# A change to a kernel

A Trainium2 kernel in raw Bass. Each change is traced through the code before it is run; then its result is given, and at the end why.

## The inputs

From the reference program:

~~~python
kernel_name = 'mk_xattn_seq_d4_seqx_r8_4c3444'
~~~

The reference program's inputs, by name, type and shape:

~~~text
x: float32 [8, 128, 256]
ctx_2048: float32 [8, 128, 256]
mask_BxS2_ik0: int32 [8, 128]
mask_BxS2_bf1: bool [8, 128]
mask_Bx1x2048_bf1: bool [8, 1, 256]
L0_xattn_Wqkv0: float32 [3072, 128]
L0_xattn_Wqkv1: float32 [3072, 128]
L0_xattn_Winj0: float32 [3072, 128]
L0_xattn_Winj1: float32 [3072, 128]
L0_xattn_Wo: float32 [128, 1024]
L0_xattn_bo: float32 [128]
L0_xattn_r_w_bias: float32 [16, 64]
L1_xattn_q_w: float32 [256, 256]
L1_xattn_q_b: float32 [256]
L1_xattn_kv_w: float32 [256, 512]
L1_xattn_kv_b: float32 [512]
L1_xattn_out_w: float32 [256, 256]
L1_xattn_out_b: float32 [256]
L1_xattn_postnorm_w: float32 [256]
L1_xattn_mlp_w1: float32 [256, 1024]
L1_xattn_mlp_b1: float32 [1024]
L1_xattn_mlp_w2: float32 [1024, 256]
L1_xattn_mlp_b2: float32 [256]
L2_xattn_ln1_w: float32 [256]
L2_xattn_ln1_b: float32 [256]
L2_xattn_q_w: float32 [256, 256]
L2_xattn_q_b: float32 [256]
L2_xattn_k_w: float32 [256, 256]
L2_xattn_k_b: float32 [256]
L2_xattn_v_w: float32 [256, 256]
L2_xattn_v_b: float32 [256]
L2_xattn_cproj_w: float32 [256, 256]
L2_xattn_cproj_b: float32 [256]
L2_xattn_ln2_w: float32 [256]
L2_xattn_ln2_b: float32 [256]
L2_xattn_fc_w: float32 [256, 1024]
L2_xattn_fc_b: float32 [1024]
L2_xattn_proj_w: float32 [1024, 256]
L2_xattn_proj_b: float32 [256]
L3_xattn_Wq: float32 [128, 128]
L3_xattn_bq: float32 [128]
L3_xattn_Wk: float32 [128, 128]
L3_xattn_bk: float32 [128]
L3_xattn_Wv: float32 [128, 128]
L3_xattn_bv: float32 [128]
~~~

## The kernel

This version passes the check below. Parts that the changes do not touch are left out, as marked.

~~~python
from contextlib import ExitStack
import concourse.bass as bass
from concourse import mybir
from concourse.alu_op_type import AluOpType as ALU
F32 = mybir.dt.float32
BF16 = mybir.dt.bfloat16
I32 = mybir.dt.int32
U8 = mybir.dt.uint8
ACT = mybir.ActivationFunctionType
AX_X = mybir.AxisListType.X
P = 128
B = 8
D = 256
NH = 16
HG = 4
# ... lines 16 to 21 stand in the diff
for _name, _n in (("bo", 1), ("rwb", 8), ("qb1", 2), ("kb1", 2), ("b1", 8), ("qb2", 2), ("kb2", 2),
                  ("fcb", 8), ("bq", 1), ("bk", 1), ("pw", 2), ("ln1w", 2), ("ln1b", 2), ("ln2w", 2), ("ln2b", 2)):
    COLS[_name] = (sum(n for _, n in COLS.values()), _n)
NCOLS = sum(n for _, n in COLS.values())
ROWS = {}
for _name, _n in (("vb1", D), ("ob1", D), ("b2", D), ("vb2", D),
                  ("cb", D), ("pb", D), ("bv", P)):
    ROWS[_name] = (sum(n for _, n in ROWS.values()), _n)
NROWS = sum(n for _, n in ROWS.values())
STEPS = {0: 4, 1: 2, 2: 1, 3: 4}
SC_BASE = {0: 0, 1: 16, 2: 24, 3: 28}
SC_N = 44
PV_BASE = {0: 0, 1: 10, 2: 14, 3: 18}
PV_N = 20
MX_UNITS = [(L, g, u) for L in (0, 1) for g in range(NG) for u in [*range(STEPS[L]), "T"]]
MX_UNITS += [(2, 0, 0), (2, 1, 0), (2, 0, "T"), (2, 2, 0), (2, 3, 0), (2, 2, "T")]
MX_UNITS += [(3, g, u) for g in range(NG) for u in [*range(STEPS[3]), "T"]]
MX_N = len(MX_UNITS)
SHIFTS = [(L, g) for L, g, u in MX_UNITS if u == "T"]
SHIFT_N = len(SHIFTS)
N_MSK = 7
# ... lines 43 to 57 left out
def build(nc, z_in, ctxT_in, ctx_in, mask1, mask2, mask3, w0, wo, w1qk, w1v, w1o, w1a, w1b,
          w2qkv, w2o, w2a, w2b, w3, cols_in, rows_in, ident_in, hmask_in, sel_in, out):
    with ExitStack() as stack:
        def sb(name, shape, dt=F32):
            return stack.enter_context(nc.sbuf_tensor(name, shape, dt))
# ... lines 63 to 66 left out
        MX = [ps(f"MX{i}") for i in range(2)]
        SC = [ps(f"SC{i}") for i in range(2)]
        PV = [ps(f"PV{i}") for i in range(2)]
        GP = [ps(f"GP{i}") for i in range(2)]
# ... lines 71 to 85 left out
        sel = sb("sel", [P, 2 * HG, P], BF16)
        ones = sb("ones", [P, 64])
        stat0 = sb("stat0", [P, 20])
        work = sb("work", [P, 3 * HG * D])
        sel32 = work[:, 0:2 * HG * P].rearrange("p (h k) -> p h k", k=P)
        A0 = work[:, 0:8 * D].rearrange("p (c l) -> p c l", l=D)
        Q12 = work[:, 0:NH * P].rearrange("p (h l) -> p h l", l=P)
        Q3 = work[:].rearrange("p (h l) -> p h l", l=D)
        X, T, G = (work[:, 1024 * i:1024 * i + 1024] for i in range(3))
        zP = sb("zP", [P, D])
        uP = sb("uP", [P, D])
        zR = sb("zR", [P, D])
        uC = sb("uC", [P, D])
        hT = sb("hT", [P, 2, D])
        Q0 = sb("Q0", [P, NH, D])
        K0 = sb("K0", [P, 8, D])
        K0b = sb("K0b", [P, 2, 2, D], BF16)
        Qb = sb("Qb", [P, 2, HG, D], BF16)
# ... lines 104 to 109 stand in the diff
        x0, lat, junk, rec = (U3[:, i, :] for i in range(4))
        K1 = sb("K1", [P, 2, D])
        K1b = sb("K1b", [P, 2, D], BF16)
        V1 = sb("V1", [P, 2, NH, 32])
        K2 = sb("K2", [P, 2, P])
        K2b = sb("K2b", [P, 2, P], BF16)
        V2 = sb("V2", [P, NH, 32])
        K3 = sb("K3", [P, D])
        K3b = sb("K3b", [P, D], BF16)
        V3 = V1
        den = rec[:, 0:P]
        Ax = sb("Ax", [P, NG, P])
# ... lines 122 to 130 left out
        gate = sb("gate", [P, 2])
        half = sb("half", [P, 1])
        m1row = sb("m1row", [P, P], I32)
        m1col = sb("m1col", [P, 1], I32)
        m2row = sb("m2row", [P, P], U8)
        m2col = sb("m2col", [P, 1], U8)
        m3row = sb("m3row", [P, D], U8)
        m3col = sb("m3col", [P, 2], U8)
        b1row = sb("b1row", [P, D], BF16)
        b2row = sb("b2row", [P, P], BF16)
        b3row = sb("b3row", [P, D], BF16)
        bcol = sb("bcol", [P, 5])
# ... lines 143 to 155 left out
        ld_proj, ld_cols, ld_par, ld_rows, ld_wo, ld_w1, ld_w2, ld_w3, ld_mlp, ld_ctx, ld_res, ld_msk, ld_c3, st_u3, st_out = (
            sem(n) for n in ("ld_proj", "ld_cols", "ld_par", "ld_rows", "ld_wo", "ld_w1", "ld_w2", "ld_w3", "ld_mlp", "ld_ctx",
                             "ld_res", "ld_msk", "ld_c3", "st_u3", "st_out"))
        const_p, const_v = sem("const_p"), sem("const_v")
        mx_full = [sem(f"mx_full{i}") for i in range(2)]
        gp_full = [sem(f"gp_full{i}") for i in range(2)]
        sc_full, pv_done, den_done = sem("sc_full"), sem("pv_done"), sem("den_done")
        mx_done, nmT_ready, p_ready, ps_ready = (
            sem(n) for n in ("mx_done", "nmT_ready", "p_ready", "ps_ready"))
        (s_Q0, s_Qb, s_K0, s_V0, s_A0, s_x0, s_x0T, s_var0, s_pow0, s_latT, s_lat, s_hT, s_Qx, s_K1, s_K1b, s_V1, s_K2,
         s_K2b, s_V2, s_K3, s_K3b, s_v3, s_V3, s_Ax, s_U3) = (sem("s_" + n) for n in (
             "Q0", "Qb", "K0", "V0", "A0", "x0", "x0T", "var0", "pow0", "latT", "lat", "hT", "Qx", "K1", "K1b", "V1", "K2",
             "K2b", "V2", "K3", "K3b", "v3", "V3", "Ax", "U3"))
# ... lines 169 to 171 left out
        (s_msk, s_xm, s_nst, s_ninv, s_xn, s_v, s_std, s_o3) = (
            sem("s_" + n) for n in ("msk", "xm", "nst", "ninv", "xn", "v", "std", "o3"))
        v_step, p_step, f_step, v_apart, p_apart = (
            sem(n) for n in ("v_step", "p_step", "f_step", "v_apart", "p_apart"))
# ... lines 176 to 179 left out
        class Order:
# ... lines 181 to 185 left out
            def bank_taken(self, name):
                n = self.names.index(name) - 2
                if n < 0 and self.b is None:
# ... lines 189 to 191 left out
                else:
                    name = self.names[n]
                    k = (0 if self.b is None else self.b + 1) if name in PROJ else self.b
# ... lines 195 to 202 left out
        def mx_bank_taken(b, n):
# ... lines 204 to 207 left out
            return mx_done, SC_N * k + SC_BASE[L] + g * STEPS[L] + u + 1
# ... lines 209 to 217 left out
        def wait(eng, s, value):
            if isinstance(value, int) and value <= 0:
                return
            eng.wait_ge(s, value)
        class Apart:
            def __init__(self, eng, scratch, s, per_batch):
                self.eng, self.scratch, self.s, self.per_batch = eng, scratch, s, per_batch
            def begin(self, b):
                self.b, self.n = b, 0
            def wait(self, *waits):
                for s, v in waits:
                    wait(self.eng, s, v)
                wait(self.eng, self.s, self.b * self.per_batch + self.n)
                self.eng.tensor_tensor(self.scratch, half[:], half[:], ALU.add).then_inc(self.s, 1)
                self.n += 1
            def end(self):
                assert self.n == self.per_batch, self.n
        class Chain:
# ... lines 236 to 239 left out
            def step(self, instruction, apart=None):
                instruction.then_inc(self.s, 1)
                self.n += 1
                if apart is not None:
                    apart.wait((self.s, self.b * self.per_batch + self.n))
# ... lines 245 to 250 left out
        def unit_heads(L, g, u):
            if L in (0, 3):
                h = HG * g + 2 * (u // 2)
                return [h, h + 1], u % 2, D
            return list(range(HG * g, HG * g + HG)), u if L == 1 else 0, P
        def order_of_maxima(L):
            steps = STEPS[L]
            before = [[] for _ in range(NG * steps + 1)]
# ... lines 259 to 261 left out
            for _, g, u in (unit for unit in MX_UNITS if unit[0] == L):
                at = g * steps - 1 if u == "T" else g * steps + u - steps - 1
# ... lines 264 to 266 left out
        def early_maxima(n):
            units = order_of_maxima(0)[-1]
            if n is None:
# ... lines 270 to 280 left out
        def _(sp):
            def load_mlp(a, c):
                sp.dma_start(WA[:], a).then_inc(ld_mlp, 16)
                sp.dma_start(WB[:], c).then_inc(ld_mlp, 16)
            sp.dma_start(zP[:], z_in[0]).then_inc(ld_proj, 16)
            sp.dma_start(uP[:], ctx_in[0]).then_inc(ld_proj, 16)
            for i in range(6):
                sp.dma_start(W0[:, i], w0[i]).then_inc(ld_w0[i], 16)
                if i == 0:
                    sp.dma_start(cols[:], cols_in).then_inc(ld_cols, 16)
                if i == 2:
                    sp.dma_start(ident[:], ident_in).then_inc(ld_par, 16)
                    sp.dma_start(hmask[:], hmask_in).then_inc(ld_par, 16)
                    sp.dma_start(sel32, sel_in).then_inc(ld_par, 16)
            sp.dma_start(WO[:], wo).then_inc(ld_wo, 16)
            sp.dma_start(rows[:], rows_in.to_broadcast([P, NROWS])).then_inc(ld_rows, 16)
            for dst, src in ((W1QK, w1qk), (W1V, w1v), (W1O, w1o)):
                sp.dma_start(dst[:], src).then_inc(ld_w1, 16)
            load_mlp(w1a, w1b)
            for dst, src in ((W2QKV, w2qkv), (W2O, w2o)):
                sp.dma_start(dst[:], src).then_inc(ld_w2, 16)
            sp.dma_start(W3[:], w3).then_inc(ld_w3, 16)
            def store_batch(b):
                sp.wait_ge(s_o3, b + 1)
                sp.dma_start(out[b], C3[:, 3, :]).then_inc(st_out, 16)
            def body(b):
                wait(sp, s_V3, b)
                sp.dma_start(hT[:, :, 0:P], ctxT_in[b]).then_inc(ld_ctx, 16)
                sp.dma_start(uC[:], ctx_in[b]).then_inc(ld_ctx, 16)
# ... lines 310 to 318 stand in the diff
                    sp.dma_start(m3col[:, c:c + 1], mask3[b][:, c * P:c * P + P].rearrange("o p -> p o"))\
                        .then_inc(ld_msk, 16)
                if not is_last(b):
                    for s in (s_Q0, s_K0, s_V0):
                        sp.wait_ge(s, 4 * b + 4)
                    sp.dma_start(zP[:], z_in[b + 1]).then_inc(ld_proj, 16)
                    sp.dma_start(uP[:], ctx_in[b + 1]).then_inc(ld_proj, 16)
                if not is_first(b):
                    store_batch(b - 1)
                sp.wait_ge(s_x1, b + 1)
                load_mlp(w2a, w2b)
                if not is_last(b):
                    sp.wait_ge(s_x3, b + 1)
                    load_mlp(w1a, w1b)
                sp.wait_ge(s_U3, 2 * b + 2)
                sp.dma_start(scratch, U3[:]).then_inc(st_u3, 16)
                sp.wait_ge(st_u3, 16 * b + 16)
                for q in range(3):
                    for g in range(NG):
                        src = scratch.rearrange("(s r) g i -> g s r i", r=32)[g][:, 8 * q:8 * q + 8, :]
                        sp.dma_start(C3[32 * g:32 * g + 32, q, :], src).then_inc(ld_c3, 16)
            every_batch(sp, body)
            store_batch(B - 1)
            sp.wait_ge(st_out, 16 * B)
        @block.tensor
        def _(pe):
            def project(name, o, k):
# ... lines 346 to 351 left out
                if name[0] in "qk":
                    for c in range(2):
                        piece, at = divmod((2 * i + c + (8 if name[0] == "k" else 0)) * P, 512)
                        pe.wait_ge(ld_w0[piece], 16)
                        for s in range(2):
                            dst = GP[bank][:, c * D + s * P:c * D + s * P + P]
                            pe.matmul(dst, W0[:, piece, 2 * s, at:at + P], zP[:, s * P:s * P + P],
                                      start=True, stop=False)
                            mm = pe.matmul(dst, W0[:, piece, 2 * s + 1, at:at + P], uP[:, s * P:s * P + P],
                                           start=False, stop=True)
                else:
                    s, w = divmod(i, 2)
                    pe.wait_ge(ld_w0[4 + w], 16)
                    pe.matmul(GP[bank][:], zP[:, s * P:s * P + P], W0[:, 4 + w, 2 * s, :], start=True, stop=False)
# ... lines 366 to 372 stand in the diff
                    pe.wait_ge(s_Qb, 16 * b + 4 * L + g + 1)
                    if g == 0:
                        for s, v in ready:
                            pe.wait_ge(s, v)
                    if L == 0:
                        pe.wait_ge(s_K0, 4 * b + g + 1)
                def maxima(g, u):
# ... lines 380 to 390 stand in the diff
                        per = HG // steps
                        parts = [(HG * g + per * u + j, 0) for j in range(per)]
# ... lines 393 to 399 stand in the diff
                    rows_out = MX[n % 2][:].bitcast(BF16)
                    wait(pe, *mx_bank_taken(b, n))
                    pe.wait_ge(mx_done, SC_N * b + SC_BASE[L] + (g + (2 if L == 2 else 1)) * steps)
                    if L == 2:
                        mm = pe.transpose(rows_out[0:8, 0:P], nm[:, g // 2].rearrange("p s k -> p (s k)"), identb[:])
                    else:
                        for s in range(halves):
                            mm = pe.transpose(rows_out[0:4, s * P:s * P + P], nm[:, g % 2, s, :], identb[:])
                    mm.then_inc(mx_full[n % 2], 1)
                def make(g, u):
                    if u == "T":
                        shift_rows(g)
# ... lines 412 to 415 left out
                return make
            def attention(b, o, L, make, K, Qf, V, v_ready, between=None, beside=None, amid=None):
                steps = STEPS[L]
                def scores(g, u):
                    n = SC_BASE[L] + g * steps + u
                    heads, kc, w = unit_heads(L, g, u)
                    wait(pe, p_ready, SC_N * b + n - 1)
                    if u == 0:
                        pe.wait_ge(nmT_ready, shifts(b, L, g))
                    for j, h in enumerate(heads):
                        dst = SC[n % 2][:, j * w:j * w + w]
                        which, shift = (sel[:, h % 8, :], g // 2) if L == 2 else (sel[:, h % HG, :], g % 2)
                        pe.matmul(dst, which, nmT[:, shift, 0:w], start=(j == 0), stop=False, skip_group_check=True)
                    pe.matmul(SC[n % 2][:].rearrange("p (h l) -> p h l", l=w), K(heads[0])[:, kc * P:kc * P + P],
                              Qf(heads[0], len(heads)), start=False, stop=True, skip_group_check=True)\
                        .then_inc(sc_full, 1)
                def pv(g, u):
                    n = SC_BASE[L] + g * steps + u
                    heads, kc, w = unit_heads(L, g, u)
                    m = PV_BASE[L] + {0: 2 * g + u // 2, 3: g // 2}.get(L, g)
                    pe.wait_ge(p_ready, SC_N * b + n + 1)
                    if (kc == 0 if L == 0 else u == 0 and (L < 3 or g % 2 == 0)):
                        wait(pe, *pv_bank_taken(b, m))
                    at = w * (g % 2) if L == 3 else 0
                    for j, h in enumerate(heads):
                        if L == 0:
                            dst, v = PV[m % 2][64 * j:64 * j + 64, 0:D], V[:, kc, h * 64:h * 64 + 64]
                        else:
                            s = 32 * (h % HG)
                            dst, v = PV[m % 2][s:s + 32, at:at + w], V(h, kc)
                        mm = pe.matmul(dst, v, Pr[:, n % 4, j * w:j * w + w], start=(kc == 0),
                                       stop=(kc == 1 or L == 2), skip_group_check=True)
                    mm.then_inc(pv_done, 1)
                def denominator(c):
                    pe.wait_ge(ps_ready, 8 * b + c + 1)
                    for j in range(2):
                        mm = pe.matmul(PV[c % 2][64 * j:64 * j + 64, D:2 * D], ones[:],
                                       Psum[:, c % 2, j * D:j * D + D], start=True, stop=True,
                                       skip_group_check=True)
                    mm.then_inc(den_done, 1)
                def out_chunk(c):
# ... lines 457 to 461 left out
                    mm = pe.matmul(GP[bank][:, 0:D], WO[:, c, :], A0[:, c, :], start=(c == 0), stop=(c == 7),
                                   skip_group_check=True)
                    if c == 7:
                        mm.then_inc(gp_full[bank], 1)
                if L != 0:
                    for g, u in order_of_maxima(L)[-1]:
                        if (g, u) == (0, "T") and amid:
                            amid()
                        make(g, u)
                units = [(g, u) for g in range(NG) for u in range(steps)]
                for n, (g, u) in enumerate(units):
                    for unit in order_of_maxima(L)[n]:
                        make(*unit)
# ... lines 475 to 479 left out
                    if beside:
                        beside(n)
                    if L == 0 and n % 2 and n >= 3:
                        denominator((n - 3) // 2)
                    if L == 0 and n % 2 and n >= 7:
                        out_chunk((n - 7) // 2)
                pv(*units[-2])
                pv(*units[-1])
                if L == 0:
                    denominator(7)
                    for c in range(5, 8):
                        if c == 7:
# ... lines 492 to 498 stand in the diff
                    if not is_last(b):
                        for name in names:
                            project(name, o, b + 1)
                def begin(name, *ready):
                    bank, n = o.at(name)
                    pe.wait_ge(*o.bank_taken(name))
                    for s, v in ready:
                        pe.wait_ge(s, v)
                    return GP[bank], gp_full[bank]
                def transpose_pair(name, src, ready):
                    g, full = begin(name, ready)
                    for c in range(2):
                        mm = pe.transpose(g[:, c * P:c * P + P], src[:, c * P:c * P + P], ident[:])
                    mm.then_inc(full, 1)
                def heads_T(name, W, rhs, width, *ready):
                    g, full = begin(name, *ready)
                    for m in range(2):
                        for c in range(2):
                            mm = pe.matmul(g[:, m * width:m * width + width], W[:, c, m * P:m * P + P], rhs(c),
                                           start=(c == 0), stop=(c == 1), skip_group_check=True)
                    mm.then_inc(full, 1)
                def slots_out(name, W, which):
                    g, full = begin(name)
# ... lines 522 to 524 left out
                    mm.then_inc(full, 1)
                def mlp_in(name, *ready):
                    g, full = begin(name, *ready)
                    for j in range(4):
                        f = 4 * int(name[1]) + j
                        for c in range(2):
                            mm = pe.matmul(g[:, j * P:j * P + P], WA[:, c, f * P:f * P + P], oT[:, c, :],
                                           start=(c == 0), stop=(c == 1), skip_group_check=True)
                    mm.then_inc(full, 1)
                def mlp_out(name, which):
                    g, full = begin(name)
# ... lines 536 to 539 left out
                    mm.then_inc(full, 1)
                attention(b, o, 0, maxima0(b), lambda h: K0[:, h // 2, :], lambda h, n: Q0[:, h:h + n, :], V0, (s_V0, 4 * b + 4),
                          lambda: fill("kp0"))
                wait(pe, *pv_bank_taken(b, 8))
# ... lines 544 to 549 left out
                heads_T("k1", W1QK[:, 1], lambda c: hT[:, c, :], D, (ld_ctx, 32 * b + 32))
                def v1(name, kc):
                    g, full = begin(name)
                    for c in range(2):
                        mm = pe.matmul(g[:, 0:D], hT[:, c, kc * P:kc * P + P], W1V[:, c, :],
                                       start=(c == 0), stop=(c == 1))
                    mm.then_inc(full, 1)
                v1("v1", 1)
                def amid1():
                    wait(pe, *pv_bank_taken(b, 9))
                    for c in range(2):
                        mm = pe.transpose(PV[1][:, c * P:c * P + P], hT[:, c, P:D], ident[:])
# ... lines 562 to 569 stand in the diff
                fill("qp1")
                transpose_pair("oT", xb, (s_xb, 3 * b + 1))
                fill("vp0")
                mlp_in("m0", (s_oT, 3 * b + 1), (ld_mlp, 64 * b + 32))
                mlp_in("m1")
                heads_T("k2", W2QKV[:, 1], lambda c: hT[:, c, 0:P], P, (ld_w2, 32))
                fill("vp1")
                mlp_out("w2", 0)
                fill("qp2")
                g, full = begin("v2")
                for c in range(2):
                    mm = pe.matmul(g[:, 0:D], hT[:, c, 0:P], W2QKV[:, 2, c, :], start=(c == 0), stop=(c == 1))
                mm.then_inc(full, 1)
                transpose_pair("yT", xb, (s_xb, 3 * b + 2))
# ... lines 584 to 590 stand in the diff
                g, full = begin("k3", (ld_w3, 16))
                pe.matmul(g[:, 0:D], W3[:, 1, :], uC[:], start=True, stop=True).then_inc(full, 1)
                transpose_pair("yT2", xb, (s_xb, 3 * b + 3))
                g, full = begin("v3")
                for kc in range(2):
                    mm = pe.matmul(g[:, kc * P:kc * P + P], uC[:, kc * P:kc * P + P], W3[:, 2, :],
                                   start=True, stop=True, skip_group_check=True)
                mm.then_inc(full, 1)
                mlp_in("n0", (s_oT, 3 * b + 3), (ld_mlp, 64 * b + 64))
                mlp_in("n1")
                fill("vp3")
# ... lines 602 to 608 stand in the diff
                        for unit in early_maxima(n):
                            make0(*unit)
                attention(b, o, 3, make, lambda h: K3[:], lambda h, n: Q3[:, h % 12:h % 12 + n, :], lambda h, kc: V3[:, kc, h, :],
                          (s_V3, b + 1), beside=beside, amid=lambda: fill("qp3"))
            for name in PROJ:
                project(name, prologue, 0)
            pe.wait_ge(const_v, 2)
            pe.wait_ge(const_p, 1)
            pe.wait_ge(ld_par, 48)
            for unit in early_maxima(None):
                maxima0(0)(*unit)
            every_batch(pe, body)
        @block.scalar
        def _(act):
# ... lines 623 to 635 left out
            def shift_rows(b, L, g):
                n = MX_UNITS.index((L, g, "T"))
                w = D if L in (0, 3) else P
                act.wait_ge(mx_full[n % 2], b * (MX_N // 2) + n // 2 + 1)
                rows, ring = (8, g // 2) if L == 2 else (4, g % 2)
                act.activation(nmT[0:rows, ring, 0:w], MX[n % 2][:].bitcast(BF16)[0:rows, 0:w], ACT.Copy)\
                    .then_inc(nmT_ready, 1)
            def cast(b, L, g):
                j = 4 * L + g - 2
                k, j = (b - 1, j + 16) if j < 0 else (b, j)
                wait(act, mx_done, SC_N * k + SC_BASE[j // 4] + (j % 4 + 1) * STEPS[j // 4])
                dst = Qb[:, g % 2]
                if L == 0:
                    act.wait_ge(s_K0, 4 * b + g + 1)
                    act.activation(K0b[:, g % 2], K0[:, 2 * g:2 * g + 2, :], ACT.Copy)
                    act.wait_ge(s_Q0, 4 * b + g + 1)
                    src = Q0[:, HG * g:HG * g + HG, :]
                elif L == 3:
                    act.wait_ge(s_Qx, 12 * b + 9 + g)
                    src = Q3[:, HG * (g % 3):HG * (g % 3) + HG, :]
                else:
                    act.wait_ge(s_Qx, 12 * b + 4 * (L - 1) + g + 1)
                    dst, src = Qb[:, g % 2, :, 0:P], Q12[:, HG * g:HG * g + HG, :]
                act.activation(dst, src, ACT.Copy).then_inc(s_Qb, 1)
            def early(b):
                return [lambda: cast(b, 0, 0), lambda: cast(b, 0, 1), lambda: shift_rows(b, 0, 0)]
            def attention(b, L, scale, after=None, amid=None, filling=None):
                steps = STEPS[L]
                def exp(n):
                    kc = unit_heads(L, *divmod(n, steps))[1]
                    n += SC_BASE[L]
                    act.wait_ge(sc_full, SC_N * b + n + 1)
                    wait(act, pv_done, SC_N * b + n - 3)
                    if 4 <= n < 20:
                        act.wait_ge(ps_ready, 8 * b + (n - 4) // 2 + 1)
                    bias = {0: 0.0, 1: bcol[:, kc:kc + 1], 2: bcol[:, 2:3], 3: bcol[:, 3 + kc:4 + kc]}[L]
                    act.activation(Pr[:, n % 4, :], SC[n % 2][:], ACT.Exp, bias=bias, scale=scale)\
# ... lines 673 to 687 left out
                for n in range(NG * steps):
# ... lines 689 to 692 left out
                    g, u = divmod(n + steps + 3, steps)
# ... lines 694 to 697 left out
            def std3(b):
                act.wait_ge(s_v, b + 1)
                wait(act, st_out, 16 * b)
                act.activation(C3[:, 3, :], C3[:, 1, :], ACT.Sqrt).then_inc(s_std, 1)
            def mlp(b, which, between, after=lambda: None):
                for i in range(2):
                    h = slice(512 * i, 512 * i + 512)
                    act.wait_ge(s_X, 4 * b + 2 * which + i + 1)
                    act.activation(T[:, h], X[:, h], ACT.Square, scale=GELU_A ** 0.5).then_inc(s_sq, 1)
                between()
                for i in range(2):
                    h = slice(512 * i, 512 * i + 512)
                    act.wait_ge(s_T, 4 * b + 2 * which + i + 1)
                    act.activation(T[:, h], T[:, h], ACT.Tanh, scale=GELU_C).then_inc(s_th, 1)
                after()
            def body(b):
# ... lines 714 to 718 left out
                def turned(name, weight, bias=None):
                    g = take(o, name)
                    for c in range(2):
                        ins = act.activation(oT[:, c, :], g[:, c * P:c * P + P], ACT.Identity, scale=col(weight, c),
                                             bias=col(bias, c) if bias else 0.0)
                    ins.then_inc(s_oT, 1)
                def keys(name, K, bias, width, s):
                    g = take(o, name)
                    for m in range(len(bias)):
                        ins = act.activation(K[:, m, :], g[:, m * width:m * width + width], ACT.Identity,
                                             bias=bias[m])
                    ins.then_inc(s, 1)
                def keys_bf16(K, Kb, s, sb):
                    act.wait_ge(s, b + 1)
                    act.activation(Kb, K, ACT.Copy).then_inc(sb, 1)
# ... lines 734 to 740 left out
                def keys1():
                    keys("k1", K1[:], [col("kb1", 0), col("kb1", 1)], D, s_K1)
                    keys_bf16(K1[:], K1b[:], s_K1, s_K1b)
                attention(b, 1, 1.0 / 16, amid=keys1, filling=latents)
                act.wait_ge(s_xa, 2 * b + 1)
                act.activation(junk, xa[:], ACT.Square, accum_out=stat[:, 0:1]).then_inc(s_ssq, 1)
                turned("oT", "pw")
                fill("vp0")
                mlp(b, 0, lambda: keys("k2", K2[:], [col("kb2", 0), col("kb2", 1)], P, s_K2),
                    lambda: keys_bf16(K2[:], K2b[:], s_K2, s_K2b))
# ... lines 751 to 754 left out
                keys("k3", K3[:].unsqueeze(1), [col("bk")], D, s_K3)
# ... lines 756 to 759 left out
                mlp(b, 1, lambda: None, lambda: (squares(), keys_bf16(K3[:], K3b[:], s_K3, s_K3b)))
                fill("vp3")
                def sums(i):
                    act.wait_ge(pv_done, SC_N * b + SC_BASE[3] + 8 * i + 8)
                    wait(act, st_u3, 16 * b)
# ... lines 765 to 774 left out
                for i, (src, func) in enumerate(((xm, ACT.Copy), (xm, ACT.Square), (m3, ACT.Copy))):
                    act.activation(junk3, src[:], func, accum_out=stat[:, 4 + i:5 + i]).then_inc(s_nst, 1)
                    act.wait_ge(s_nst, 3 * b + i + 1)
            for name in PROJ[4:]:
                project(name, prologue)
            act.wait_ge(const_v, 2)
            act.wait_ge(const_p, 1)
            act.wait_ge(ld_cols, 16)
            for step in early(0):
                step()
            every_batch(act, body)
            std3(B - 1)
        @block.vector
# ... lines 788 to 794 stand in the diff
                return GP[bank]
            def project(name, o):
                g = take(o, name)
                i = int(name[-1])
                for r in range(2):
                    p = slice(64 * r, 64 * r + 64)
                    bias = colrange("rwb", 2 * i, 2 * i + 2)[p].unsqueeze(2).to_broadcast([64, 2, D])
                    ins = dve.tensor_tensor(Q0[p, 4 * i + r:4 * i + r + 3:2, :],
# ... lines 803 to 823 stand in the diff
                        if (g, u) == (0, "T"):
                            amid()
                        maxima(b, L, g, u)
                for n in range(NG * STEPS[L]):
                    for unit in order_of_maxima(L)[n]:
                        maxima(b, L, *unit)
                    if after_step:
                        after_step(n)
            def quotient0(b, c):
                dve.wait_ge(den_done, 8 * b + c + 1)
                wait(dve, s_Ax, 8 * b) if c == 0 else dve.wait_ge(s_A0, 8 * b + c)
                chain.step(dve.reciprocal(rec, PV[c % 2][:, D:2 * D]))
                dve.tensor_tensor(A0[:, c, :], PV[c % 2][:, 0:D], rec, ALU.mult).then_inc(s_A0, 1)
            def quotient(b, L, g):
                bank = PV[(PV_BASE[L] + g) % 2][:, 0:P]
                used = NG * (L - 1) + g
                apart.wait((s_Ax, 8 * b + used) if used else (s_A0, 8 * b + 8),
                           (pv_done, SC_N * b + SC_BASE[L] + (g + 1) * STEPS[L]))
# ... lines 842 to 844 left out
            def blocks12(o, name, bias):
                g = take(o, name)
                for i in range(NG):
                    dve.scalar_tensor_tensor(
                        out=Q12[:, HG * i:HG * i + HG, :],
                        in0=g[:, i // 2 * P:i // 2 * P + P].unsqueeze(1).to_broadcast([P, HG, P]),
                        scalar=col(bias, i // 2),
                        in1=hmask[:, HG * (i % 2):HG * (i % 2) + HG].unsqueeze(2).to_broadcast([P, HG, P]),
                        op0=ALU.add, op1=ALU.mult).then_inc(s_Qx, 1)
            def block3(b, o, i):
                g = take(o, "q3")
                at = HG * (i % 3)
                if i == 3:
                    dve.wait_ge(sc_full, SC_N * b + SC_BASE[3] + 4)
                k = HG * i + 8
                blocks = [(Q3[:, at:at + HG, :], s_Qx)]
                if i == 0:
                    dve.wait_ge(mx_done, SC_N * b + SC_BASE[2] + 3 * STEPS[2])
                    blocks.insert(0, (Qb[:, 0], s_Qb))
                for dst, s in blocks:
                    dve.scalar_tensor_tensor(
                        out=dst, in0=g[:, 0:D].unsqueeze(1).to_broadcast([P, HG, D]), scalar=col("bq"),
                        in1=hmask[:, k:k + HG].unsqueeze(2).to_broadcast([P, HG, D]),
                        op0=ALU.add, op1=ALU.mult).then_inc(s, 1)
            def mlp(b, o, names, bias, which):
                for i, name in enumerate(names):
                    g = take(o, name)
                    h = slice(512 * i, 512 * i + 512)
                    dve.tensor_tensor(X[:, h].rearrange("p (f k) -> p f k", k=P),
                                      g[:].rearrange("p (f k) -> p f k", k=P),
                                      colrange(bias, 4 * i, 4 * i + 4).unsqueeze(2).to_broadcast([P, 4, P]),
                                      ALU.add).then_inc(s_X, 1)
                for i in range(2):
                    h = slice(512 * i, 512 * i + 512)
                    dve.wait_ge(s_sq, 4 * b + 2 * which + i + 1)
                    dve.scalar_tensor_tensor(out=T[:, h], in0=T[:, h], scalar=1.0, in1=X[:, h], op0=ALU.add,
                                             op1=ALU.mult).then_inc(s_T, 1)
                for i in range(2):
                    h = slice(512 * i, 512 * i + 512)
                    dve.wait_ge(s_th, 4 * b + 2 * which + i + 1)
                    dve.scalar_tensor_tensor(out=G[:, h], in0=T[:, h], scalar=1.0, in1=X[:, h], op0=ALU.add,
                                             op1=ALU.mult).then_inc(s_G, 1)
            def layer_norm(b, src, ready, k, meanwhile=lambda: None):
                dve.wait_ge(*ready)
                chain.step(dve.bn_stats(stat[:, 8:14], src[:]), apart)
                chain.step(dve.bn_aggr(stat[:, 14:16], stat[:, 8:14]))
                dve.tensor_scalar(stat[:, 1:2], stat[:, 15:16], 1e-5, None, ALU.add).then_inc(s_var, 1)
# ... lines 892 to 904 left out
            def output3(b):
# ... lines 906 to 908 left out
                ending.step(dve.tensor_tensor(C3[:, 3, :], C3[:, 3, :], C3[:, 0, :], ALU.add))
                dve.tensor_tensor(C3[:, 3, :], C3[:, 3, :], m3[:], ALU.mult).then_inc(s_o3, 1)
                ending.end()
            def body(b):
                o = order_of(b)
                chain.begin(b)
                apart.begin(b)
# ... lines 916 to 919 left out
                def steps0(n):
                    if n == 4:
                        wait(dve, st_u3, 16 * b)
# ... lines 923 to 926 left out
                def v1(name, kc):
                    g = take(o, name)
                    dve.tensor_tensor(V1[:, kc, :, 0:16], g[:, 0:D].rearrange("p (h d) -> p h d", d=16),
                                      row("vb1").rearrange("p (h d) -> p h d", d=16), ALU.add).then_inc(s_V1, 1)
# ... lines 931 to 935 left out
                dve.scalar_tensor_tensor(out=x0, in0=g[:, 0:D], scalar=col("bo"), in1=zR[:], op0=ALU.add,
                                         op1=ALU.add).then_inc(s_x0, 1)
                dve.wait_ge(s_x0T, b + 1)
                g = PV[0]
                for c in range(2):
                    ins = dve.bn_stats(stat0[:, 6 * c:6 * c + 6], g[:, c * P:c * P + P])
                chain.step(ins, apart)
                for c in range(2):
                    ins = dve.bn_aggr(stat0[:, 12 + 2 * c:14 + 2 * c], stat0[:, 6 * c:6 * c + 6])
                chain.step(ins)
                dve.tensor_scalar(stat0[:, 16:18], stat0[:, 13:16:2], 1e-5, None, ALU.add).then_inc(s_var0, 1)
                dve.wait_ge(s_pow0, b + 1)
                for c in range(2):
                    ins = dve.tensor_scalar(hT[:, c, P:D], g[:, c * P:c * P + P], stat0[:, 12 + 2 * c:13 + 2 * c],
# ... lines 950 to 955 stand in the diff
                        quotient(b, 1, (n - 4) // 2)
                    if n == 5 and not is_first(b):
                        output3(b - 1)
                attention(b, 1, steps1, lambda: (v1("v1c", 0), fill("qp0")))
                quotient(b, 1, 2)
                quotient(b, 1, 3)
                g = take(o, "o1")
                dve.wait_ge(s_res1, 2 * b + 1)
                dve.tensor_tensor(xa[:], g[:, 0:D], res1[:], ALU.add).then_inc(s_xa, 1)
                dve.wait_ge(s_ssq, b + 1)
                dve.tensor_scalar(stat[:, 1:2], stat[:, 0:1], 1.0 / D, 1e-6, ALU.mult, ALU.add).then_inc(s_var, 1)
                fill("qp1")
# ... lines 968 to 973 left out
                dve.scalar_tensor_tensor(out=x1[:], in0=g[:, 0:D], scalar=0.5, in1=res2[:], op0=ALU.mult,
                                         op1=ALU.add).then_inc(s_x1, 1)
                def meanwhile():
                    fill("qp2")
                    g = take(o, "v2")
                    dve.tensor_tensor(V2[:, :, 0:16], g[:, 0:D].rearrange("p (h d) -> p h d", d=16),
                                      row("vb2").rearrange("p (h d) -> p h d", d=16), ALU.add).then_inc(s_V2, 1)
# ... lines 981 to 987 left out
                dve.tensor_tensor(xa[:], g[:, 0:D], res1[:], ALU.add).then_inc(s_xa, 1)
                layer_norm(b, xa, (s_xa, 2 * b + 2), 3)
                g = take(o, "v3")
                dve.tensor_tensor(V3[:, :, :, 0:8], g[:, 0:D].rearrange("p (c h d) -> p c h d", c=2, d=8),
                                  row("bv").rearrange("p (h d) -> p h d", d=8).unsqueeze(1)
                                  .to_broadcast([P, 2, NH, 8]), ALU.add).then_inc(s_v3, 1)
# ... lines 994 to 996 left out
                dve.scalar_tensor_tensor(out=x3[:], in0=g[:, 0:D], scalar=0.5, in1=res2[:], op0=ALU.mult,
                                         op1=ALU.add).then_inc(s_x3, 1)
# ... lines 999 to 1011 left out
                apart.end()
# ... lines 1013 to 1022 left out
            dve.tensor_copy(sel[:], sel32).then_inc(const_v, 1)
# ... lines 1024 to 1028 left out
            output3(B - 1)
        @block.gpsimd
        def _(pool):
            chain = Chain(pool, p_step, P_STEPS)
            apart = Apart(pool, gate[:, 0:1], p_apart, 4)
            def power(b, k):
                pool.wait_ge(s_var, 3 * b + k)
                pool.tensor_tensor(stat[:, 2:3], stat[:, 1:2], half[:], ALU.pow).then_inc(s_pow, 1)
            def body(b):
                chain.begin(b)
                apart.begin(b)
                for c in range(8):
# ... lines 1041 to 1048 stand in the diff
                    pool.wait_ge(p_ready, SC_N * b + n + 2)
                    wait(pool, den_done, 8 * b + c - 1)
                    pool.tensor_tensor(Psum[:, c % 2, :], Pr[:, n % 4, :], Pr[:, (n + 1) % 4, :], ALU.add)\
                        .then_inc(ps_ready, 1)
                pool.wait_ge(s_var0, b + 1)
                pool.tensor_tensor(stat0[:, 18:20], stat0[:, 16:18], half[:].to_broadcast([P, 2]), ALU.pow)\
                    .then_inc(s_pow0, 1)
                pool.wait_ge(s_lat, b + 1)
                pool.tensor_tensor(res1[:], lat, row("ob1"), ALU.add).then_inc(s_res1, 1)
                pool.tensor_tensor(res2[:], lat, row("b2"), ALU.add).then_inc(s_res2, 1)
                apart.wait((s_o3, b))
                pool.tensor_scalar(m3[:], m3row[:], 0.0, None, ALU.add).then_inc(s_msk, 1)
# ... lines 1061 to 1063 left out
                pool.tensor_tensor(res1[:], x1[:], row("cb"), ALU.add).then_inc(s_res1, 1)
                power(b, 3)
                pool.tensor_tensor(res2[:], xa[:], row("pb"), ALU.add).then_inc(s_res2, 1)
                pool.wait_ge(s_x3, b + 1)
                pool.wait_ge(s_msk, N_MSK * (b + 1))
                pool.tensor_tensor(xm[:], x3[:], m3[:], ALU.mult).then_inc(s_xm, 1)
                pool.wait_ge(s_ninv, b + 1)
                chain.step(pool.tensor_tensor(stat3[:, 0:1], stat[:, 4:5], stat[:, 7:8], ALU.mult))
                chain.step(pool.tensor_tensor(stat3[:, 1:2], stat[:, 5:6], stat[:, 7:8], ALU.mult))
                chain.step(pool.tensor_tensor(stat3[:, 2:3], stat3[:, 0:1], stat3[:, 0:1], ALU.mult))
                chain.step(pool.tensor_tensor(stat3[:, 1:2], stat3[:, 1:2], stat3[:, 2:3], ALU.subtract), apart)
                chain.step(pool.tensor_scalar(stat3[:, 1:2], stat3[:, 1:2], 0.0, 1e-5, ALU.max, ALU.add))
                chain.step(pool.tensor_tensor(stat3[:, 1:2], stat3[:, 1:2], half[:], ALU.pow), apart)
                chain.step(pool.tensor_scalar(xn[:], xm[:], stat3[:, 0:1], stat3[:, 1:2], ALU.subtract, ALU.mult))
                pool.tensor_tensor(xn[:], xn[:], m3[:], ALU.mult).then_inc(s_xn, 1)
# ... lines 1079 to 1086 stand in the diff
            pool.wait_ge(const_p, 1)
            pool.wait_ge(ld_rows, 16)
            every_batch(pool, body)
def launch_constants(np):
    ident = np.eye(P, dtype=np.float32)
    p = np.arange(P)
    hmask = np.concatenate([p[:, None] // 16 == np.arange(8)[None], p[:, None] // 8 == np.arange(16)[None]], axis=1)
    sel = np.zeros((P, 2 * HG, P), np.float32)
    for h in range(2 * HG):
        sel[h, h] = 1.0
    return ident, hmask.astype(np.float32), sel
def kernel(**inputs):
# ... lines 1099 to 1104 left out
    def chunks(w):
        return w.reshape(-1, P, w.shape[1]).transpose(1, 0, 2)
    def columns(v):
        return v.reshape(-1, P).T
    def slots(w):
        out = np.zeros((NG, HG, 32, w.shape[1]), w.dtype)
        out[:, :, :16] = w.reshape(NG, HG, 16, -1)
# ... lines 1112 to 1122 left out
    ident, hmask, sel = launch_constants(np)
    arrays = {
        "z_in": a["x"], "ctxT_in": a["ctx_2048"].transpose(0, 2, 1).reshape(B, 2, P, P).transpose(0, 2, 1, 3),
        "ctx_in": a["ctx_2048"],
        "mask1": a["mask_BxS2_ik0"].reshape(B, 1, P),
        "mask2": a["mask_BxS2_bf1"].view(np.uint8).reshape(B, 1, P),
# ... lines 1129 to 1138 left out
        "ident_in": ident, "hmask_in": hmask, "sel_in": sel,
# ... lines 1140 to 1142 left out
    args = [nc.dram_tensor(n, v.shape, mybir.dt.from_np(v.dtype), kind="ExternalInput").ap()
# ... lines 1144 to 1148 left out
~~~

## The check

Each version is built for the chip and then run in the instruction-level simulator with its race detector on. The run must end, and the outputs must be finite and agree with the reference within bounds. A version can fail by a data race, a semaphore race, a deadlock, NaN or inf, wrong values, a read of memory that it has not written, or a refusal by the build. The simulator fills memory that was never written with NaN and refuses most reads of bytes that still belong to an earlier tile.

## Change 1, to the kernel above

~~~diff
--- before.py
+++ after.py
@@ -16,6 +16,7 @@
 NG = NH // HG
 NQKV = 3 * NH * 64
 NEG = -(2.0 ** 100)
+FAR = 3e38
 GELU_C = 0.7978845608028654
 GELU_A = 0.044715
 COLS = {}
@@ -104,6 +105,7 @@
         V0 = sb("V0", [P, 2, 1024])
         Pr = sb("Pr", [P, 4, 512])
         Psum = sb("Psum", [P, 2, 512])
+        unread = sb("unread", [P, 512], BF16)
         nm = sb("nm", [P, 2, 2, HG], BF16)
         nmT = sb("nmT", [P, 2, D], BF16)
         U3 = sb("U3", [P, NG, D])
@@ -310,9 +312,9 @@
                 wait(sp, s_x0, b)
                 sp.dma_start(zR[:], z_in[b]).then_inc(ld_res, 16)
                 wait(sp, s_msk, N_MSK * b)
-                sp.dma_start(m1row[0:1, :], mask1[b]).then_inc(ld_msk, 16)
+                sp.dma_start(m1row[:], mask1[b].to_broadcast([P, P])).then_inc(ld_msk, 16)
                 sp.dma_start(m1col[:], mask1[b].rearrange("o p -> p o")).then_inc(ld_msk, 16)
-                sp.dma_start(m2row[0:1, :], mask2[b]).then_inc(ld_msk, 16)
+                sp.dma_start(m2row[:], mask2[b].to_broadcast([P, P])).then_inc(ld_msk, 16)
                 sp.dma_start(m2col[:], mask2[b].rearrange("o p -> p o")).then_inc(ld_msk, 16)
                 sp.dma_start(m3row[:], mask3[b].to_broadcast([P, D])).then_inc(ld_msk, 16)
                 for c in range(2):
@@ -366,7 +368,7 @@
                     mm = pe.matmul(GP[bank][:], uP[:, s * P:s * P + P], W0[:, 4 + w, 2 * s + 1, :],
                                    start=False, stop=True)
                 mm.then_inc(gp_full[bank], 1)
-            def maxima_pass(b, L, Kb, mrow, ready):
+            def maxima_pass(b, L, Kb, ready):
                 steps = STEPS[L]
                 halves = 2 if L in (0, 3) else 1
                 def ready_group(g):
@@ -380,11 +382,6 @@
                     n = MX_UNITS.index((L, g, u))
                     dst = MX[n % 2]
                     wait(pe, *mx_bank_taken(b, n))
-                    if mrow is not None:
-                        keys = mrow.shape[1]
-                        pe.matmul(dst[:].rearrange("p (a k) -> p a k", k=keys), sel[:, 0, :],
-                                  mrow.unsqueeze(1).to_broadcast([P, 512 // keys, keys]), start=True, stop=False,
-                                  skip_group_check=True)
                     if L in (0, 3):
                         parts = [(HG * g + u, s) for s in range(2)]
                     else:
@@ -393,7 +390,7 @@
                     w = 512 // len(parts)
                     for j, (h, s) in enumerate(parts):
                         mm = pe.matmul(dst[:, j * w:j * w + w], Qb[:, g % 2, h % HG, s * P:s * P + P], Kb(h),
-                                       start=mrow is None, stop=True, skip_group_check=True)
+                                       start=True, stop=True, skip_group_check=True)
                     mm.then_inc(mx_full[n % 2], 1)
                 def shift_rows(g):
                     n = MX_UNITS.index((L, g, "T"))
@@ -492,7 +489,7 @@
                             between()
                         out_chunk(c)
             def maxima0(b):
-                return maxima_pass(b, 0, lambda h: K0b[:, h // HG % 2, h // 2 % 2, :], None, [])
+                return maxima_pass(b, 0, lambda h: K0b[:, h // HG % 2, h // 2 % 2, :], [])
             def body(b):
                 o = order_of(b)
                 def fill(*names):
@@ -562,8 +559,7 @@
                     mm.then_inc(s_latT, 1)
                     v1("v1c", 0)
                     fill("qp0")
-                make = maxima_pass(b, 1, lambda h: K1b[:, h // 8, :], b1row[:],
-                                   [(s_K1b, b + 1), (s_msk, N_MSK * b + N_MSK - 1)])
+                make = maxima_pass(b, 1, lambda h: K1b[:, h // 8, :], [(s_K1b, b + 1)])
                 attention(b, o, 1, make, lambda h: K1[:, h // 8, :], lambda h, n: Q12[:, h:h + n, :],
                           lambda h, kc: V1[:, kc, h, :], (s_V1, 2 * b + 2), amid=amid1)
                 slots_out("o1", W1O, 0)
@@ -584,7 +580,7 @@
                 fill("vp2")
                 heads_T("q2", W2QKV[:, 0], lambda c: oT[:, c, :], P, (s_oT, 3 * b + 2))
                 fill("kp3")
-                make = maxima_pass(b, 2, lambda h: K2b[:, h // 8, :], b2row[:], [(s_K2b, b + 1)])
+                make = maxima_pass(b, 2, lambda h: K2b[:, h // 8, :], [(s_K2b, b + 1)])
                 attention(b, o, 2, make, lambda h: K2[:, h // 8, :], lambda h, n: Q12[:, h:h + n, :],
                           lambda h, kc: V2[:, h, :], (s_V2, b + 1))
                 slots_out("o2", W2O, 1)
@@ -602,7 +598,7 @@
                 mlp_out("w4", 1)
                 g, full = begin("q3", (s_x3, b + 1))
                 pe.matmul(g[:, 0:D], W3[:, 0, :], x3[:], start=True, stop=True).then_inc(full, 1)
-                make = maxima_pass(b, 3, lambda h: K3b[:], b3row[:], [(s_K3b, b + 1)])
+                make = maxima_pass(b, 3, lambda h: K3b[:], [(s_K3b, b + 1)])
                 make0 = None if is_last(b) else maxima0(b + 1)
                 def beside(n):
                     if make0:
@@ -788,7 +784,7 @@
         def _(dve):
             chain = Chain(dve, v_step, V_STEPS)
             ending = Chain(dve, f_step, F_STEPS)
-            apart = Apart(dve, gate[:, 1:2], v_apart, 11)
+            apart = Apart(dve, gate[:, 1:2], v_apart, 11 + 8 + 4 + 16)
             def take(o, name):
                 bank, n = o.at(name)
                 dve.wait_ge(gp_full[bank], n + 1)
@@ -803,21 +799,27 @@
                                             g[p, :].rearrange("p (c l) -> p c l", c=2), bias, ALU.add)
                 ins.then_inc(s_Q0, 1)
             def maxima(b, L, g, u):
-                steps = STEPS[L]
-                halves = 2 if L in (0, 3) else 1
                 if u == "T":
                     return
                 n = MX_UNITS.index((L, g, u))
-                dve.wait_ge(mx_full[n % 2], b * (MX_N // 2) + n // 2 + 1)
-                if halves == 2:
-                    dst, a = nm[:, g % 2, :, u], 2
-                elif L == 2:
-                    dst, a = nm[:, g // 2, g % 2, :], HG
-                else:
-                    a = HG // steps
-                    dst = nm[:, g % 2, 0, a * u:a * u + a]
-                dve.tensor_reduce(dst, MX[n % 2][:].rearrange("p (a k) -> p a k", a=a), AX_X, ALU.max,
-                                  negate=True).then_inc(mx_done, 1)
+                full = (mx_full[n % 2], b * (MX_N // 2) + n // 2 + 1)
+                if L == 0:
+                    dve.wait_ge(*full)
+                    dve.tensor_reduce(nm[:, g % 2, :, u], MX[n % 2][:].rearrange("p (a k) -> p a k", a=2), AX_X,
+                                      ALU.max, negate=True).then_inc(mx_done, 1)
+                    return
+                addend = (None, b1row, b2row, b3row)[L]
+                keys = addend.shape[1]
+                apart.wait(full, (mx_done, SC_N * b + SC_BASE[L] + STEPS[L] * g + u))
+                for a in range(512 // keys):
+                    if L == 1:
+                        dst = nm[:, g % 2, 0, 2 * u + a:2 * u + a + 1]
+                    else:
+                        dst = nm[:, g // 2, g % 2, a:a + 1] if L == 2 else nm[:, g % 2, a, u:u + 1]
+                    ins = dve.tensor_tensor_reduce(out=unread[:, a * keys:a * keys + keys], in0=MX[n % 2][:, a * keys:a * keys + keys],
+                                                   in1=addend[:], scale=-1.0, scalar=FAR, op0=ALU.add, op1=ALU.min,
+                                                   accum_out=dst)
+                ins.then_inc(mx_done, 1)
             def attention(b, L, after_step=None, amid=lambda: None):
                 if L != 0:
                     for g, u in order_of_maxima(L)[-1]:
@@ -950,6 +952,7 @@
                                             stat0[:, 18 + c:19 + c], ALU.subtract, ALU.mult)
                 ins.then_inc(s_hT, 1)
                 blocks12(o, "q1", "qb1")
+                dve.wait_ge(s_msk, N_MSK * b + N_MSK - 1)
                 v1("v1", 1)
                 def steps1(n):
                     if n >= 4 and n % 2 == 0:
@@ -1041,8 +1044,8 @@
                     if c == 4:
                         apart.wait((ld_msk, 112 * b + 112))
                         for dst, src, value in (
-                                (b1row[0:1, 0:P], m1row[0:1, :], NEG), (b2row[0:1, :], m2row[0:1, :], NEG),
-                                (b3row[0:1, :], m3row[0:1, :], NEG), (bcol[:, 0:1], m1col[:], NEG / 16),
+                                (b1row[:, 0:P], m1row[:], NEG), (b2row[:], m2row[:], NEG),
+                                (b3row[:], m3row[:], NEG), (bcol[:, 0:1], m1col[:], NEG / 16),
                                 (bcol[:, 2:3], m2col[:], NEG / 4), (bcol[:, 3:5], m3col[:], NEG * 8.0 ** -0.5)):
                             pool.tensor_scalar(dst, src, 0.0, value, ALU.is_equal, ALU.mult).then_inc(s_msk, 1)
                     n = 2 * c
@@ -1079,8 +1082,6 @@
                 chain.end()
                 apart.end()
             pool.memset(b1row[:], 0.0)
-            pool.memset(b2row[:], 0.0)
-            pool.memset(b3row[:], 0.0)
             pool.memset(bcol[:], 0.0)
             pool.memset(half[:], -0.5)
             pool.memset(ones[:], 1.0).then_inc(const_p, 1)
~~~

### Trace

1. Hunks in order.
 - `FAR = 3e38` is a new constant.
 - `unread` is a new SBUF buffer [P, 512] BF16, 1024 bytes per partition.
 - The `m1row` and `m2row` loads become broadcasts over 128 partitions, still on `ld_msk`.
 - `maxima_pass` loses `mrow` and its matmul; the product now has `start=True` always (MX banks).
 - The PE calls for L=1, 2, 3 lose the mask argument, and L=1 loses its `s_msk` wait.
 - The DVE `apart` budget becomes 11 + 8 + 4 + 16 = 39.
 - DVE `maxima` for L≥1 uses `tensor_tensor_reduce` on MX, `b1row`/`b2row`/`b3row`, `unread` and `nm`.
 - DVE gets a wait on `s_msk` before `v1("v1", 1)`.
 - Pool writes the three mask rows on all partitions; two memsets go.

2. Loads. Do the DMA counts still meet `apart.wait((ld_msk, 112 * b + 112))`? The DMAs are m1row, m1col, m2row, m2col, m3row and two of m3col: 7 × 16 = 112. The sources are [1, 128], the destinations [128, 128], in the form `m3row` uses. Each stays I32 to I32 or U8 to U8, so no cast is asked of the SP queue. Overwriting for batch b is held by `wait(sp, s_msk, N_MSK * b)`, which needs all seven Pool reads of batch b-1 (six in the loop plus `m3`). Closed.

3. Removed memsets: are any bytes of `b2row` or `b3row` read unwritten? `b2row` is [P, 128] and is written by `(b2row[:], m2row[:], NEG)`; `b3row` is [P, 256], written from `m3row[:]`. Both are complete on all partitions. `b1row` is 256 wide, columns 0..127 come from the mask, 128..255 keep the retained `memset(b1row[:], 0.0)`. `K1` comes from `hT`, whose columns 0:P are context and P:D latents, so zero on the second half is right. Nothing unwritten remains.

4. Does DVE see the rows? It waits `s_msk >= 7b + 6`. The six increments at c == 4 cover b1row, b2row, b3row and three bcol writes; the seventh belongs to `m3`, issued later on Pool, after `apart.wait((s_o3, b))`. For b=0 the threshold is 6, for b=3 it is 27, for b=7 it is 55. Could the seventh stand in for one of the six? Its neighbour waits for L0 products such as `s_lat` first, and `s_o3` of batch b is produced only by `output3(b - 1)` inside `steps1`, which DVE reaches after this wait. For b≥1 the seventh therefore cannot be counted in this wait. For b=0 `s_o3 >= 0` is vacuous, but Pool passes `s_lat >= 1` and the power step first, and its queue is strict FIFO per core; completion of an instruction is joined over the cores. The threshold is also the one PE waited on earlier.

5. Does that new wait make a cycle? Pool reaches c == 4 after c = 0..3, needing `p_ready >= 44b + 8`, `den_done`, and `ld_msk`. The first two come from L0 work of batch b, whose DVE part is issued before the x0 and hT part. The SP mask loads need `s_x0 >= b` and `s_msk >= 7b`, both from batch b-1. `m3`, which does need a later DVE `output3`, is not in the six. No cycle.

6. The removed PE wait also guarded ACT reading `bcol` in `exp`. Is the order kept? ACT's exp waits `sc_full`; PE's scores wait `nmT_ready`; the row shift waits `mx_full`; the transpose waits `mx_done`; DVE reached that maximum after its `s_msk` wait. The chain is complete for g=0 and later groups.

7. Overwriting the rows: can Pool in batch b rewrite `b3row` while DVE reads it for L3 of b-1? Before c == 4 Pool has waited `p_ready >= 44b + 8`, so all 44 exps of batch b-1 are done. Exp 43 needs the last L3 maxima through the chain of step 6. Closed.

8. PE after the removal: for L=2 there are four parts with `start=True` in one bank. Each part is one matmul on disjoint columns. The Trainium skill says `start` (its first_mm flag) clears written bits over the bank, not data, so earlier parts stay readable. L=1 and L=3 have two parts of 256. The bank is retaken through `mx_bank_taken`, which counts `mx_done`, or `nmT_ready` after a T unit.

9. Layout of the DVE results. L=1: `keys` 256, two trips, unit u=0 writes columns 0, 1, u=1 writes 2, 3; the heads are `HG*g + 2u + j`. L=2: `keys` 128, four trips, `nm[:, g // 2, g % 2, a]`; g=3 goes to [1, 1, a]. L=3: `keys` 256, a is the query half, `nm[:, g % 2, a, u]`. These match the removed `dst` forms.

10. Arithmetic: with scale -1, the stream is -(x + mask), reduced by min from 3e38. That equals the negated maximum. A masked entry is +2^100, far below 3e38 and inside bf16 range; a wholly masked row gives +2^100, as the old sum did. Result dtype stays bf16, as the old negated reduction had it. `min` adds nothing up, so bf16 here loses only the final rounding. Whether the builder objects to a bf16 `accum_out` is not shown, and the order of scale and reduction inside the instruction is taken from its argument names.

11. Operands: `in0` is the only PSUM tensor, `in1` is SBUF, all start at partition 0, so the second-PSUM-input and quadrant warnings do not apply. The output goes to SBUF.

12. `unread` is rewritten by every unit. Is the overwrite ordered? `apart.wait(full, (mx_done, SC_N * b + SC_BASE[L] + STEPS[L] * g + u))`: for (1,0,0) it is 44b + 16; (2,1,0) gives 44b + 25; (3,3,3) gives 44b + 43. Each equals the number of earlier units, all already issued on DVE, so it is reached, and the previous writer is complete. Trips inside one unit write disjoint slices. Only the last trip increments `mx_done`; the VectorE queue is strict FIFO and the drain separates the ops, so the last trip stands for the earlier ones.

13. `apart` count: L1 has 4×2 = 8 units, L2 4, L3 16; T units return earlier and L0 does not call it. 28 added to 11 agrees with `end()`, which asserts it. `begin` and `end` enclose the attention calls of L1, L2 and L3, though the L3 call lies in left-out lines. Its self-wait `b*39 + n` names earlier increments of the same engine.

14. `nm` reuse against PE transposes: DVE still waits `mx_full` of the unit, issued after those transposes on PE, where matmuls complete in program order. Unchanged in strength.

15. Space: the growth is 1 KiB. Several declarations are left out, so the total cannot be formed; the printed shapes suggest a full SBUF, which leaves a residual doubt.

16. Weighing: no fault is met on the printed lines. The riskiest new access is the DVE read of the mask rows with the shared write to `unread`, closed by `dve.wait_ge(s_msk, N_MSK * b + N_MSK - 1)` and by the `mx_done` wait in `apart.wait`. What remains is a builder refusal over space or the accumulator output. The forecast is a pass.

Verdict before the run: it passes the check (chance of passing: 77 in 100).

### Result

The version passed the check.

## Why change 1 passed

A near version failed with a data race:

~~~text
RaceCondition: Single-core race (core 0)
WRITE(unread) without proper synchronization with prior op WRITE(unread) which is DVE instruction #62, but this WRITE is only synchronized with DVE instructions through #59.
Prior Instruction I-4460 : DVE TENSOR_TENSOR_REDUCE_ADD_MIN out=[dt.bfloat16@unread_set:[[256, 128], [1, 256]], dt.bfloat16@nm_set:[[16, 128], [1, 1]]] in=[dt.float32@MX0_set:[[512, 128], [1, 256]], dt.bfloat16@b1row_set:[[256, 128], [1, 256]], 300000000000000000000000000000000000000, -1] isa_opcode=174 verify=True op_name=TENSOR_TENSOR_REDUCE_ADD_MIN rd1_en=True subdim=0 shape=CustomDveShape.TTSS imm2=0.0 row=1 perf_max=0 stateful=False 
[cut]
~~~

From that version to this one:

~~~diff
--- before.py
+++ after.py
@@ -106,5 +106,5 @@
         Pr = sb("Pr", [P, 4, 512])
         Psum = sb("Psum", [P, 2, 512])
-        unread = sb("unread", [P, D], BF16)
+        unread = sb("unread", [P, 512], BF16)
         nm = sb("nm", [P, 2, 2, HG], BF16)
         nmT = sb("nmT", [P, 2, D], BF16)
@@ -811,5 +811,5 @@
                 addend = (None, b1row, b2row, b3row)[L]
                 keys = addend.shape[1]
-                apart.wait(full)
+                apart.wait(full, (mx_done, SC_N * b + SC_BASE[L] + STEPS[L] * g + u))
                 for a in range(512 // keys):
                     if L == 1:
@@ -817,5 +817,5 @@
                     else:
                         dst = nm[:, g // 2, g % 2, a:a + 1] if L == 2 else nm[:, g % 2, a, u:u + 1]
-                    ins = dve.tensor_tensor_reduce(out=unread[:, 0:keys], in0=MX[n % 2][:, a * keys:a * keys + keys],
+                    ins = dve.tensor_tensor_reduce(out=unread[:, a * keys:a * keys + keys], in0=MX[n % 2][:, a * keys:a * keys + keys],
                                                    in1=addend[:], scale=-1.0, scalar=FAR, op0=ALU.add, op1=ALU.min,
                                                    accum_out=dst)
~~~

The easiest place to break is `unread`, a dump that every `tensor_tensor_reduce` must write and nobody reads. Two DVE writes to the same bytes need a wait or an explicit drain between them; the message reports such a pair "without proper synchronization".

The near version wrote `unread[:, 0:keys]` on every trip and waited only `apart.wait(full)`. Its run names a prior write, DVE #62, on `MX0` with `b1row`, while the later write is synchronized only through #59. The later write is cut off. Likely it is trip a=1 of the same unit, since no wait stands inside the `for a` loop; unit (1,0,0) has index 20 and so uses `MX0`.

Three lines differ here, and they make two changes. `out=unread[:, a * keys:a * keys + keys]`, in a buffer widened to 512, gives the trips of one unit disjoint columns: 0:256 and 256:512 in layers 1 and 3, four blocks of 128 in layer 2. `(mx_done, SC_N * b + SC_BASE[L] + STEPS[L] * g + u)` makes each unit wait for the one before, so the next unit may reuse the columns. The value equals the number of units already issued: 16, 25 and 43 past 44b for (1,0,0), (2,1,0) and (3,3,3), so it cannot deadlock. No run of a version with only one of these two changes is shown.

On a chip. No chip run of this version is shown, and a pass in the simulator leaves that open.

The trace in hindsight. The forecast was right. Step 12 decided it: disjoint slices inside a unit, `mx_done` between units, both in the printed code; its values 16, 25 and 43 recount correctly.

One reason there is false: "the drain separates the ops". The Vector engine page calls the DRAIN "not a data-visibility fence" and adds that a next op that is not held starts earlier. The disjoint slices need no drain between the trips of one unit. They do not show that the last trip's `mx_done` stands for the earlier trips, whose columns the next unit rewrites; that rests on the engine's in-order queue, and the checker accepted it.

Step 13 says only that "the L3 call lies in left-out lines"; the DVE call for layer 2 is not printed either. Its sum 11 + 28 = 39 holds.

The pass settles for the checker the doubts of steps 10 and 15: the bf16 `accum_out`, the order of scale and reduction, and SBUF space.

To carry over. When a reduction is replaced by instructions that must also write an unread output, check that dump like any buffer: disjoint columns among instructions with no wait between them, and a completion wait before the columns are reused.
